# A change to a kernel

A Trainium2 kernel in Tile for eight cores. Each change is traced through the code before it is run; then its result is given, and at the end why.

## The inputs

From the reference program:

~~~python
kernel_name = 'mk_audio_tower_d1_tok_audfeat512_r4_236433'
~~~

The reference program's inputs, by name, type and shape, before any split over the cores:

~~~text
x: bfloat16 [16, 64, 750]
L0_tok_w1: bfloat16 [202, 808]
L0_tok_b1: bfloat16 [808]
L0_tok_w2: bfloat16 [808, 128]
L0_tok_b2: bfloat16 [128]
L0_attn_W_qkv: bfloat16 [128, 1536]
L0_attn_W_out: bfloat16 [512, 128]
L0_attn_b_out: bfloat16 [128]
L0_ffn_Wr: bfloat16 [128, 8]
L0_ffn_W1: bfloat16 [8, 128, 512]
L0_ffn_b1: bfloat16 [8, 512]
L0_ffn_W2: bfloat16 [8, 512, 128]
L0_ffn_b2: bfloat16 [8, 128]
~~~

## The kernel

This version passes the check below.

~~~python
import math
import ml_dtypes
import numpy as np
import concourse.bass as bass
from concourse import mybir
from concourse.kernels.custom_comms.mesh import tile_mesh_allgather_device
F32 = mybir.dt.float32
F16 = mybir.dt.float16
BF = mybir.dt.bfloat16
ALU = mybir.AluOpType
AF = mybir.ActivationFunctionType
AX = mybir.AxisListType.X
GROUPS = [list(range(8))]
TINY = 1e-9
KWAYS = 16
ROUNDS = 5
WARM = 4
FAR = 0.25
PASSES = 10
BRANCHERS = [mybir.EngineType.PE, mybir.EngineType.Activation, mybir.EngineType.DVE, mybir.EngineType.Pool, mybir.EngineType.SP]
def input_shard_spec():
    return {"x": (("core_a", "core_b", "hbm"), None, None)}
def _dft_table():
    n = np.arange(200)[:, None]
    k = np.arange(101)[None, :]
    ang = 2.0 * np.pi * ((n * k) % 200) / 200.0
    c, s = np.cos(ang), -np.sin(ang)
    s[:, 0] = 0.0
    s[:, 100] = 0.0
    full = np.stack([c, s], axis=1)
    hi = full.astype(np.float16)
    lo = (full - hi.astype(np.float64)).astype(np.float16)
    t = np.stack([hi, lo], axis=1).reshape(2, 100, 2, 2, 101)
    return np.ascontiguousarray(t.transpose(1, 0, 2, 3, 4))
def kernel(tc, ins, outs):
    nc = tc.nc
    out = outs[0]
    dft_d = nc.inline_tensor(_dft_table(), name="dft_const")
    id_d = nc.inline_tensor(np.eye(128, dtype=np.float32), name="ident_const")
    sel = np.zeros((128, 4, 128), np.float16)
    for p in range(128):
        m = (p % 64) // 2
        if m < 4:
            sel[p, m, :] = -1.0
    sel_d = nc.inline_tensor(sel, name="sel_const")
    small = np.zeros((128, 64), np.float32)
    small[:, 0] = np.arange(128) % 16 + 1
    small[:, 8:24] = np.arange(128)[:, None] % 16 == np.arange(16)[None, :]
    small[:, 24] = -0.5
    small[:, 25] = TINY
    small[:, 26] = math.e
    small[:, 27] = 0.5
    small[:, 30 : 30 + ROUNDS] = 2.0 / (KWAYS + 1.0) ** np.arange(1, ROUNDS + 1)
    small[:, 28] = np.arange(128) > 0
    small[:, 29] = np.arange(128) == 0
    zero_d = nc.inline_tensor(np.zeros((1, 4096), ml_dtypes.bfloat16), name="zero_const")
    small_d = nc.inline_tensor(small, name="small_const")
    ij = np.add.outer(np.arange(9), np.arange(9)).astype(np.float32)
    ij[0, 0] = 1e-30
    rec_d = nc.inline_tensor(np.tile((1.0 / ij).reshape(1, 81), (128, 1)).astype(np.float32), name="rec_const")
    with (
        tc.sbuf_pool(name="const", bufs=1) as cst,
        tc.sbuf_pool(name="work", bufs=2) as wk,
        tc.sbuf_pool(name="one", bufs=1) as one,
        tc.psum_pool(name="ps", bufs=1) as pp,
    ):
        def ps2(shape, dtype=F32):
            return pp.tile(shape, dtype, name="pwide", tag="pwide", bufs=2)
        def psr(shape, dtype=F32):
            return pp.tile(shape, dtype, name="prow", tag="prow", bufs=2)
        def ps1(shape, dtype=F32):
            return pp.tile(shape, dtype, name="pnarrow", tag="pnarrow", bufs=2)
        nc.scalar.preload_act_table_set("natural_log_exp_and_others")
        xt = one.tile([128, 800], BF, name="xt")
        nc.sync.dma_start(out=xt[:, 0:750], in_=ins["x"][:].rearrange("b c f -> (b c) f"))
        idf = cst.tile([128, 128], F32, name="idf")
        nc.scalar.dma_start(out=idf[:], in_=id_d[:, :])
        dft = cst.tile([100, 2, 2, 2, 101], F16, name="dft")
        nc.scalar.dma_start(out=dft[:], in_=dft_d[:])
        small = cst.tile([128, 64], F32, name="small")
        nc.scalar.dma_start(out=small[:], in_=small_d[:, :])
        w1t = cst.tile([102, 2, 808], BF, name="w1t")
        w1 = ins["L0_tok_w1"]
        nc.sync.dma_start(out=w1t[0:101, 0, :], in_=w1[0:101, :])
        nc.sync.dma_start(out=w1t[0:101, 1, :], in_=w1[101:202, :])
        nc.sync.dma_start(out=w1t[101:102, 0, :], in_=ins["L0_tok_b1"][:].unsqueeze(0))
        w2t = cst.tile([102, 8, 128], BF, name="w2t")
        nc.sync.dma_start(out=w2t[0:101, :, :], in_=ins["L0_tok_w2"][:].rearrange("(m p) d -> p m d", p=101))
        nc.sync.dma_start(out=w2t[101:102, 0, :], in_=ins["L0_tok_b2"][:].unsqueeze(0))
        wqkv = cst.tile([128, 1536], BF, name="wqkv")
        nc.sync.dma_start(out=wqkv[:], in_=ins["L0_attn_W_qkv"][:, :])
        wo = cst.tile([128, 4, 128], BF, name="wo")
        nc.sync.dma_start(out=wo[:], in_=ins["L0_attn_W_out"][:].rearrange("(m p) d -> p m d", p=128))
        rec = cst.tile([128, 81], F32, name="rec")
        nc.sync.dma_start(out=rec[:], in_=rec_d[:, :])
        sel = cst.tile([128, 4, 128], F16, name="sel")
        nc.sync.dma_start(out=sel[:], in_=sel_d[:])
        bout = cst.tile([128, 128], BF, name="bout")
        nc.sync.dma_start(out=bout[:], in_=ins["L0_attn_b_out"][:].partition_broadcast(128))
        wr = cst.tile([128, 8], BF, name="wr")
        nc.sync.dma_start(out=wr[:], in_=ins["L0_ffn_Wr"][:, :])
        wr0 = cst.tile([128, 8], BF, name="wr0")
        nc.sync.dma_start(out=wr0[:], in_=ins["L0_ffn_Wr"][0, :].partition_broadcast(128))
        fw1 = cst.tile([128, 8, 512], BF, name="fw1")
        nc.sync.dma_start(out=fw1[1:128], in_=ins["L0_ffn_W1"][:, 1:128, :].rearrange("e d f -> d e f"))
        nc.sync.dma_start(out=fw1[0:1], in_=ins["L0_ffn_b1"][:].unsqueeze(0))
        g1_0 = one.tile([128, 8, 4, 256], BF, name="g1_0")
        fw0 = g1_0[:, 0:4].rearrange("p a c t -> p (a c t)").rearrange("p (e f) -> p e f", e=8)
        nc.sync.dma_start(out=fw0[1:128], in_=ins["L0_ffn_W1"][:, 0, :].partition_broadcast(127))
        nc.sync.dma_start(out=fw0[0:1], in_=zero_d[:, :].rearrange("o (e f) -> o e f", e=8))
        fw2 = cst.tile([128, 8, 4, 128], BF, name="fw2")
        nc.sync.dma_start(out=fw2[:], in_=ins["L0_ffn_W2"][:].rearrange("e (p c) d -> p e c d", c=4))
        fb2 = cst.tile([8, 128], BF, name="fb2")
        nc.sync.dma_start(out=fb2[:], in_=ins["L0_ffn_b2"][:, :])
        nc.vector.memset(xt[:, 750:800], 0.0)
        ones_h = cst.tile([128, 128], F16, name="ones_h")
        nc.vector.memset(ones_h[:], 1.0)
        warm_in = cst.tile([128, 512], F16, name="warm_in")
        nc.vector.memset(warm_in[:], 1.0)
        def keep_warm(dst, n):
            for _ in range(n):
                nc.tensor.matmul(dst, ones_h[:], warm_in[:, 0 : dst.shape[1]], start=True, stop=True)
        idb = cst.tile([128, 128], BF, name="idb")
        nc.vector.tensor_copy(idb[:], idf[:])
        idh = cst.tile([128, 128], F16, name="idh")
        nc.vector.tensor_copy(idh[:], idf[:])
        featA = one.tile([102, 512], F16, name="featA")
        nc.gpsimd.memset(featA[:], 1.0)
        featB = one.tile([101, 512], F16, name="featB")
        h1T = one.tile([102, 8, 512], F16, name="h1T")
        nc.gpsimd.memset(h1T[:, 0, :], 1.0)
        ones_f = cst.tile([128, 128], F32, name="ones_f")
        nc.gpsimd.memset(ones_f[:], 1.0)
        t16 = [one.tile([128, 128], F16, name=f"t16_{u}") for u in range(4)]
        cnd = [one.tile([128, 8, 2, 9], F32, name=f"cnd_{u}") for u in range(4)]
        rst = cst.tile([128, 16, 9], F32, name="rst")
        nc.gpsimd.memset(rst[:], 1.0)
        nc.gpsimd.memset(rst[:, :, 0:1], 0.0)
        for u in range(4):
            nc.gpsimd.memset(t16[u][:], 0.0)
            nc.gpsimd.memset(cnd[u][:, :, 0, 0:1], -1.0)
            nc.gpsimd.memset(cnd[u][:, :, 1, 0:1], 0.0)
        nc.gpsimd.tensor_scalar_mul(w1t[0:101, 1, :], w1t[0:101, 1, :], -4.0)
        def ln_stats(src):
            st = wk.tile([128, 6], F32, name="st", tag="st", bufs=4)
            mv = wk.tile([128, 2], F32, name="mv", tag="mv", bufs=4)
            nc.vector.bn_stats(st[:], src)
            nc.vector.bn_aggr(mv[:], st[:])
            rs = wk.tile([128, 1], F32, name="rs", tag="rs", bufs=4)
            nc.gpsimd.tensor_scalar_add(rs[:], mv[:, 1:2], 1e-5)
            nc.gpsimd.tensor_tensor(rs[:], rs[:], small[:, 24:25], ALU.pow)
            return src, mv, rs
        def ln_apply(ln, dstT, room=False, ps=ps1):
            src, mv, rs = ln
            xn = wk.tile([128, 128], F16, name="xn", tag="xn", bufs=3)
            nc.vector.tensor_scalar(xn[:], src, mv[:, 0:1], rs[:], ALU.subtract, ALU.mult)
            pq = ps([128, 128], F16)
            nc.tensor.transpose(pq[:], xn[:], idh[:])
            if room:
                nc.scalar.activation(dstT, pq[:], AF.Identity, bias=small[:, 29:30], scale=small[:, 28:29])
            else:
                nc.scalar.copy(dstT, pq[:])
        hres = one.tile([128, 512], F32, name="hres")
        hatt = one.tile([128, 512], F32, name="hatt")
        far = one.tile([128, 32], F32, name="far")
        taus = one.tile([128, 32], F32, name="taus")
        xnT = one.tile([128, 512], F16, name="xnT")
        x2T = one.tile([128, 512], F16, name="x2T")
        wvT = cst.tile([128, 4, 128], BF, name="wvT")
        wvo = cst.tile([128, 2, 4, 128], F16, name="wvo")
        pdft, sqs, rs_, tt, qs = [], {}, {}, {}, {}
        def square(b):
            pd = pdft[b]
            sq = wk.tile([101, 2, 256], F32, name="sq", tag="sq")
            nc.scalar.activation(sq[:], pd[:], AF.Square, bias=small[0:101, 25:26])
            ss = wk.tile([101, 256], F32, name="ss", tag="pb")
            nc.vector.scalar_tensor_tensor(ss[:], sq[:, 0, :], 1e-18, sq[:, 1, :], ALU.max, ALU.add)
            lg = wk.tile([101, 256], F32, name="lg", tag="pa")
            nc.scalar.activation(lg[:], ss[:], AF.Ln)
            r = wk.tile([101, 256], F32, name="r", tag="r")
            nc.scalar.activation(r[:], lg[:], AF.Exp, scale=0.5)
            nc.gpsimd.tensor_copy(featA[0:101, b * 256 : b * 256 + 256], r[:])
            rs_[b] = r
        def half_angle(b):
            pd = pdft[b]
            den = wk.tile([101, 256], F32, name="den", tag="pd")
            ai = wk.tile([101, 256], F32, name="ai", tag="pc")
            nc.scalar.activation(ai[:], pd[:, 1, :], AF.Abs)
            nc.vector.tensor_tensor(den[:], ai[:], rs_[b][:], ALU.add)
            ld = wk.tile([101, 256], F32, name="ld", tag="pa")
            nc.scalar.activation(ld[:], den[:], AF.Ln)
            inv = wk.tile([101, 256], F32, name="inv", tag="pb")
            nc.scalar.activation(inv[:], ld[:], AF.Exp, scale=-1.0)
            return inv
        def tangent(b, inv):
            pd = pdft[b]
            t = wk.tile([101, 256], F32, name="t", tag="pd")
            nc.vector.scalar_tensor_tensor(t[:], pd[:, 0, :], TINY, inv[:], ALU.add, ALU.mult)
            q = wk.tile([101, 256], F32, name="q", tag="pc")
            nc.vector.tensor_scalar(q[:], pd[:, 1, :], 0.0, 0.5, ALU.is_ge, ALU.subtract)
            tt[b], qs[b] = t, q
        def angle(b):
            at = wk.tile([101, 256], F32, name="at", tag="pa")
            nc.scalar.activation(at[:], tt[b][:], AF.Arctan)
            nc.vector.scalar_tensor_tensor(featB[:, b * 256 : b * 256 + 256], at[:], math.pi / 4, qs[b][:], ALU.subtract, ALU.mult)
        def hidden(b, mh):
            cs = slice(b * 256, (b + 1) * 256)
            ph = ps2([101, 4, 256])
            for mm in range(4):
                ms = slice((mh * 4 + mm) * 101, (mh * 4 + mm + 1) * 101)
                nc.tensor.matmul(ph[:, mm, :], w1t[0:102, 0, ms], featA[:, cs], start=True, stop=False)
                nc.tensor.matmul(ph[:, mm, :], w1t[0:101, 1, ms], featB[:, cs], start=False, stop=True)
            nc.scalar.activation(h1T[0:101, mh * 4 : mh * 4 + 4, cs], ph[:], AF.Gelu)
        def embed(b):
            p2 = ps1([128, 2, 128])
            for t in range(2):
                ts_ = slice(b * 256 + t * 128, b * 256 + t * 128 + 128)
                for m in range(8):
                    k = 102 if m == 0 else 101
                    nc.tensor.matmul(p2[:, t, :], h1T[0:k, m, ts_], w2t[0:k, m, :], start=(m == 0), stop=(m == 7))
            return p2
        def norm1_stats(b, p2):
            lns = [ln_stats(p2[:, t, :]) for t in range(2)]
            nc.vector.tensor_tensor(
                hres[:, b * 256 : b * 256 + 256].rearrange("p (t d) -> p t d", t=2), p2[:],
                bout[:].unsqueeze(1).to_broadcast([128, 2, 128]), ALU.add)
            return lns
        def norm1(b, lns):
            for t in range(2):
                ln_apply(lns[t], xnT[:, b * 256 + t * 128 : b * 256 + t * 128 + 128], ps=psr)
        with tc.manual_schedule(engines={mybir.EngineType.PE, mybir.EngineType.DVE}):
            keep_warm(psr([128, 64])[:], 40)
            pt = ps1([100, 2, 4, 128], BF)
            for s in range(4):
                for kc in range(2):
                    nc.tensor.transpose(pt[:, kc, s, :], xt[:, s * 200 + kc * 100 : s * 200 + kc * 100 + 100], idb[:])
            xT = one.tile([100, 2, 2, 2, 64, 2], BF, name="xT")
            for b in range(2):
                for sh in range(2):
                    src = pt[:, :, 2 * sh : 2 * sh + 2, b * 64 : (b + 1) * 64]
                    dst = xT[:, :, b, :, :, sh]
                    if sh == 0:
                        nc.vector.tensor_copy(dst, src)
                    else:
                        nc.scalar.copy(dst, src)
            keep_warm(psr([128, 512])[:], 3)
            for b in range(2):
                pd = ps1([101, 2, 256])
                rhs = xT[:, :, b].rearrange("p k a c d -> p k (a c d)")
                for ri in range(2):
                    for i in range(4):
                        kc, hl = i // 2, i % 2
                        nc.tensor.matmul(pd[:, ri, :], dft[:, kc, hl, ri, :], rhs[:, kc, :], start=(i == 0), stop=(i == 3))
                pdft.append(pd)
            square(0)
            square(1)
            invs = [half_angle(0), half_angle(1)]
            keep_warm(psr([128, 512])[:], 9)
            pw = psr([128, 4, 128], BF)
            for m in range(4):
                nc.tensor.transpose(pw[:, m, :], wqkv[:, 1024 + m * 128 : 1152 + m * 128], idb[:])
            tangent(0, invs[0])
            nc.vector.tensor_copy(wvT[:], pw[:])
            tangent(1, invs[1])
            keep_warm(psr([128, 512])[:], 7)
            pv = ps2([128, 2, 4, 128])
            for m in range(4):
                for hf in range(2):
                    sl = slice(hf * 64, hf * 64 + 64)
                    nc.tensor.matmul(pv[:, hf, m, :], wvT[sl, m, :], wo[sl, m, :], start=True, stop=True)
            nc.vector.tensor_copy(wvo[:, 0], pv[:, 0])
            keep_warm(psr([128, 512])[:], 4)
            angle(0)
            angle(1)
            nc.vector.tensor_copy(wvo[:, 1], pv[:, 1])
            hidden(0, 0)
            hidden(0, 1)
            hidden(1, 0)
            hidden(1, 1)
            p2 = [embed(0), embed(1)]
            stats1 = [norm1_stats(b, p2[b]) for b in range(2)]
            norm1(0, stats1[0])
        w1u = cst.tile([128, 8, 512], F16, name="w1u")
        def fold(*es):
            for e in es:
                nc.gpsimd.tensor_tensor(w1u[:, e, :], fw1[:, e, :], fw0[:, e, :], ALU.subtract)
        ways_h = cst.tile([128, KWAYS], F16, name="ways_h")
        wrd = cst.tile([128, 8], F16, name="wrd")
        wrr = cst.tile([128, 128], F16, name="wrr")
        bnd = cst.tile([128, 1], F32, name="bnd")
        lgx = one.tile([128, 514], F32, name="lgx")
        def router_prep():
            nc.vector.tensor_copy(ways_h[:], small[:, 8 : 8 + KWAYS])
            nc.vector.tensor_tensor(wrd[:], wr[:], wr0[:], ALU.subtract)
            nc.vector.tensor_copy(wrr[:].rearrange("p (e k) -> p e k", k=16), wrd[:].unsqueeze(2).to_broadcast([128, 8, 16]))
            wsq = cst.tile([128, 8], F32, name="wsq")
            nc.vector.tensor_tensor(wsq[:], wr[:], wr[:], ALU.mult)
            wsr = cst.tile([128, 128], F32, name="wsr")
            nc.vector.tensor_copy(wsr[:].rearrange("p (e k) -> p e k", k=16), wsq[:].unsqueeze(2).to_broadcast([128, 8, 16]))
            return wsr
        def router_bound(wsr):
            pn = ps1([128, 1])
            nc.tensor.matmul(pn[:], wsr[:], ones_f[:, 0:1], start=True, stop=True)
            nc.vector.tensor_scalar(bnd[:], pn[:], 128.0 * 1.02, 1e-12, ALU.mult, ALU.add)
            nc.gpsimd.tensor_tensor(lgx[:, 512:513], bnd[:], small[:, 27:28], ALU.pow)
            nc.gpsimd.tensor_scalar_mul(lgx[:, 513:514], lgx[:, 512:513], -1.0)
        qT = one.tile([128, 4, 512], F16, name="qT")
        kT = one.tile([128, 4, 512], F16, name="kT")
        vp = one.tile([128, 2, 2, 8, 128], F16, name="vp")
        def att_qk(b):
            pq, pk = ps2([128, 4, 256]), ps2([128, 4, 256])
            for mp in range(2):
                for w0, p in ((0, pq), (512, pk)):
                    for m in (2 * mp, 2 * mp + 1):
                        nc.tensor.matmul(p[:, m, :], wqkv[:, w0 + m * 128 : w0 + m * 128 + 128], xnT[:, b * 256 : b * 256 + 256], start=True, stop=True)
            return pq, pk
        def att_qk_copy(b, pqk, k_engine):
            for mp in range(2):
                ms, cs = slice(2 * mp, 2 * mp + 2), slice(b * 256, b * 256 + 256)
                nc.scalar.mul(qT[:, ms, cs], pqk[0][:, ms], 0.125)
                if k_engine == "v":
                    nc.vector.tensor_copy(kT[:, ms, cs], pqk[1][:, ms])
                else:
                    nc.scalar.copy(kT[:, ms, cs], pqk[1][:, ms])
        def att_v(b):
            for t in range(2):
                pv = ps2([128, 8, 128])
                for hh in range(2):
                    nc.tensor.matmul(
                        pv[:, hh * 4 : hh * 4 + 4, :].rearrange("p a d -> p (a d)"),
                        xnT[:, b * 256 + t * 128 : b * 256 + t * 128 + 128],
                        wvo[:, hh].rearrange("p a d -> p (a d)"),
                        start=True, stop=True,
                    )
                nc.scalar.copy(vp[:, b, t], pv[:])
        class Unit:
            def __init__(self, u):
                self.u, self.b = u, u // 2
                self.c, self.t16 = cnd[u], t16[u]
                self.q, self.k = qT, kT
                self.pz = {}
            def cols(self):
                return self.queries()
            def keys(self, jt):
                return slice(self.b * 256 + jt * 128, self.b * 256 + jt * 128 + 128)
            def queries(self):
                return slice(self.u * 128, self.u * 128 + 128)
            def rows(self, r):
                mp, hf = r // 2, r % 2
                sl = slice(hf * 64, hf * 64 + 64)
                pz = psr([128, 2, 256])
                for mm in range(2):
                    m = mp * 2 + mm
                    nc.tensor.matmul(pz[:, mm, :], qT[sl, m, self.u * 128 : self.u * 128 + 128], kT[sl, m, self.b * 256 : self.b * 256 + 256], start=True, stop=True)
                self.pz[r] = pz
            def tops(self, r):
                mp, hf = r // 2, r % 2
                for mm in range(2):
                    g = hf * 4 + mp * 2 + mm
                    for a in range(2):
                        nc.vector.max(self.c[:, g, a, 1:9], self.pz[r][:, mm, a * 128 : a * 128 + 128])
            def cands(self):
                cum = wk.tile([128, 8, 2, 9], F32, name="cum", tag="cum")
                nc.vector.tensor_tensor_scan(
                    cum[:].rearrange("p g a i -> p (g a i)"), rst[:].rearrange("p g i -> p (g i)"),
                    self.c[:].rearrange("p g a i -> p (g a i)"), 0.0, ALU.mult, ALU.add)
                self.cb = wk.tile([128, 8, 81], F32, name="cb", tag="cb")
                cb4 = self.cb[:].rearrange("p g (i j) -> p g i j", j=9)
                nc.gpsimd.tensor_tensor(
                    cb4, cum[:, :, 0, :].unsqueeze(3).to_broadcast([128, 8, 9, 9]),
                    cum[:, :, 1, :].unsqueeze(2).to_broadcast([128, 8, 9, 9]), ALU.add)
                nc.gpsimd.tensor_tensor(self.cb[:], self.cb[:], rec[:].unsqueeze(1).to_broadcast([128, 8, 81]), ALU.mult)
            def start(self):
                self.tau = taus[:, self.u * 8 : self.u * 8 + 8]
                nc.vector.reduce_max(self.tau, self.cb[:], AX)
            def tau_rows(self, warm=0):
                self.tau_copy()
                self.tau_turn(warm)
            def tau_copy(self):
                view = self.t16[:].rearrange("p (h m l) -> p h m l", h=2, l=2)
                tv = self.tau.rearrange("p (h m) -> p h m", h=2)
                nc.vector.tensor_copy(view[:, :, 0:4, 0], tv)
                nc.vector.tensor_tensor(view[:, :, 0:4, 1], tv, view[:, :, 0:4, 0], ALU.subtract)
            def tau_turn(self, warm=0):
                ptau = ps1([128, 512])
                keep_warm(ptau[:, 128:512], warm)
                nc.tensor.matmul(ptau[:, 0:128], self.t16[:], idh[:], start=True, stop=True)
                self.tT = wk.tile([128, 128], F16, name="tT", tag="tT", bufs=4)
                nc.scalar.copy(self.tT[:], ptau[:, 0:128])
            def relu_pass(self, engines):
                self.aT = wk.tile([128, 2, 8, 128], F16, name="aT", tag="aT", bufs=3)
                for jt in range(2):
                    pz = ps2([128, 2, 4, 128])
                    for m in range(4):
                        for hf in range(2):
                            sl = slice(hf * 64, hf * 64 + 64)
                            nc.tensor.matmul(pz[:, hf, m, :], sel[sl, m, :], self.tT[sl, :], start=True, stop=False)
                        for hf in range(2):
                            sl = slice(hf * 64, hf * 64 + 64)
                            nc.tensor.matmul(pz[:, hf, m, :], self.k[sl, m, self.keys(jt)], self.q[sl, m, self.cols()], start=False, stop=True)
                    src = pz[:].rearrange("p h m i -> p (h m) i")
                    if engines[jt] == "a":
                        nc.scalar.activation(self.aT[:, jt], src, AF.Relu)
                    else:
                        nc.vector.tensor_scalar_max(self.aT[:, jt], src, 0.0)
            def marks(self):
                self.mk = wk.tile([128, 2, 8, 128], F16, name="mk", tag="mk")
                for jt in range(2):
                    nc.vector.tensor_single_scalar(self.mk[:, jt], self.aT[:, jt], 0.0, ALU.is_gt)
            def sums(self):
                self.psk = ps1([128, 2, 8])
                for w, src in ((0, self.aT), (1, self.mk)):
                    for g in range(8):
                        for jt in range(2):
                            nc.tensor.matmul(self.psk[:, w, g : g + 1], src[:, jt, g, :], ones_h[:, 0:1], start=(jt == 0), stop=(jt == 1))
            def newton(self, check=False):
                rk = wk.tile([128, 8], F32, name="rk", tag="rk")
                nc.vector.tensor_scalar_max(rk[:], self.psk[:, 1, :], 1.0)
                nc.vector.reciprocal(rk[:], rk[:])
                dl = wk.tile([128, 8], F32, name="dl", tag="dl")
                nc.vector.scalar_tensor_tensor(dl[:], self.psk[:, 0, :], -1.0, rk[:], ALU.add, ALU.mult)
                nc.vector.tensor_tensor(self.tau, self.tau, dl[:], ALU.add)
                if check:
                    nc.gpsimd.tensor_scalar_mul(rk[:], rk[:], FAR)
                    nc.gpsimd.tensor_tensor(far[:, self.u * 8 : self.u * 8 + 8], dl[:], rk[:], ALU.subtract)
            def values(self):
                self.po = ps1([128, 128])
                n = 0
                for jt in range(2):
                    for g in range(8):
                        nc.tensor.matmul(self.po[:], self.aT[:, jt, g, :], vp[:, self.b, jt, g, :], start=(n == 0), stop=(n == 15))
                        n += 1
            def norm(self):
                h = hatt[:, self.queries()]
                nc.vector.tensor_tensor(h, self.po[:], hres[:, self.queries()], ALU.add)
                self.ln = ln_stats(h)
            def finish(self):
                ln_apply(self.ln, x2T[:, self.queries()], True)
        class AnyUnit(Unit):
            def __init__(self, b, t):
                self.b, self.t, self.t16 = b, t, t16[0]
                self.tau = taus[:, bass.ds(b * 16 + t * 8, 8)]
                self.q = wk.tile([128, 4, 128], F16, name="qs", tag="qs")
                self.k = wk.tile([128, 4, 256], F16, name="ks", tag="ks")
                nc.scalar.copy(self.q[:], qT[:, :, self.queries()])
                nc.vector.tensor_copy(self.k[:], kT[:, :, bass.ds(b * 256, 256)])
            def keys(self, jt):
                return slice(jt * 128, jt * 128 + 128)
            def cols(self):
                return slice(0, 128)
            def queries(self):
                return bass.ds(self.b * 256 + self.t * 128, 128)
            def values(self):
                self.po = ps1([128, 128])
                for n in range(16):
                    jt, g = n // 8, n % 8
                    v = vp[:, bass.ds(self.b, 1), jt, g, :].rearrange("p o d -> p (o d)")
                    nc.tensor.matmul(self.po[:], self.aT[:, jt, g, :], v, start=(n == 0), stop=(n == 15))
        un = [Unit(u) for u in range(4)]
        ysb = one.tile([128, 8, 4, 128], BF, name="ysb")
        fw1v = w1u[:].rearrange("d e (p c) -> d e p c", c=4)
        g1 = [g1_0, {}]
        EARLY_UP, EARLY_DOWN = 4, 2
        def ffn_up(b, e):
            pf = ps2([128, 4, 256])
            for fc in range(4):
                nc.tensor.matmul(pf[:, fc, :], fw1v[:, e, :, fc], x2T[:, b * 256 : b * 256 + 256], start=True, stop=True)
            if b:
                g1[1][e] = wk.tile([128, 4, 256], BF, name="g1_1", tag="g1_1", bufs=5)
                dst = g1[1][e][:]
            else:
                dst = g1[0][:, e]
            nc.scalar.activation(dst, pf[:], AF.Gelu)
        def ffn_down(b, e, engine="a"):
            rest = ffn_down_begin(b, e)
            rest(engine)
        def ffn_down_begin(b, e):
            g = g1[1][e][:] if b else g1[0][:, e]
            py = psr([128, 2, 128])
            def token_tile(t):
                for fc in range(4):
                    nc.tensor.matmul(py[:, t, :], g[:, fc, t * 128 : t * 128 + 128], fw2[:, e, fc, :], start=(fc == 0), stop=(fc == 3))
            def rest(engine):
                token_tile(1)
                if engine:
                    down_copy(b, e, py, engine)
                return py
            token_tile(0)
            return rest
        def down_copy(b, e, py, engine):
            if engine == "a":
                nc.scalar.copy(ysb[:, e, b * 2 : b * 2 + 2], py[:])
            else:
                nc.vector.tensor_copy(ysb[:, e, b * 2 : b * 2 + 2], py[:])
        def logits(lo, hi):
            plr = ps1([128, hi - lo])
            nc.tensor.matmul(plr[:], wrr[:], x2T[:, lo:hi], start=True, stop=True)
            nc.vector.tensor_copy(lgx[:, lo:hi], plr[:])
        def at(u):
            return un[u] if 0 <= u < 4 else None
        with tc.manual_schedule(engines={mybir.EngineType.PE, mybir.EngineType.Activation, mybir.EngineType.DVE, mybir.EngineType.Pool}):
            pqk = att_qk(0)
            norm1(1, stats1[1])
            att_qk_copy(0, pqk, "v")
            for r in range(2):
                un[0].rows(r)
            un[0].tops(0)
            un[0].rows(2)
            un[0].tops(1)
            un[0].rows(3)
            att_qk_copy(1, att_qk(1), "a")
            un[0].tops(2)
            un[1].rows(0)
            un[0].tops(3)
            un[1].rows(1)
            un[0].cands()
            fold(0, 1, 2)
            att_v(0)
            un[1].tops(0)
            un[1].rows(2)
            un[1].tops(1)
            un[1].rows(3)
            att_v(1)
            un[1].tops(2)
            un[2].rows(0)
            isfar = one.tile([128, 32], F32, name="isfar")
            nfar = one.tile([128, 1], F32, name="nfar")
            anyfar = one.tile([1, 1], mybir.dt.int32, name="anyfar")
            def find_far():
                nc.vector.tensor_scalar(isfar[:], far[:], 0.0, None, ALU.is_gt, ALU.add, accum_out=nfar[:])
                pfar = ps1([1, 1])
                nc.tensor.matmul(pfar[:], nfar[:], ones_f[:, 0:1], start=True, stop=True)
                nc.vector.tensor_copy(anyfar[:], pfar[:])
            un[0].start()
            un[0].tau_rows(WARM)
            for w in range(4):
                A, B, G, C, D = at(w), at(w - 1), at(w - 2), at(w + 1), at(w + 2)
                A.relu_pass("aa")
                if w >= 2:
                    B.sums()
                    if w == 3:
                        un[0].finish()
                    B.newton(True)
                    B.tau_rows()
                    if C:
                        C.start()
                        C.tau_copy()
                    A.marks()
                    B.relu_pass("av")
                    if C:
                        C.tau_turn()
                    G.values()
                    G.norm()
                    if w == 2:
                        wsr = router_prep()
                    else:
                        router_bound(wsr)
                    continue
                if w == 0:
                    C.tops(3)
                    D.rows(1)
                    C.cands()
                    fold(3, 4)
                if B:
                    B.sums()
                if D:
                    D.tops(0)
                    D.rows(2)
                if B:
                    B.newton(True)
                    B.tau_rows()
                if D:
                    D.tops(1)
                    D.rows(3)
                A.marks()
                if B:
                    B.relu_pass("aa")
                D.tops(2)
                if w < 1:
                    un[3].rows(0)
                C.start()
                C.tau_rows(WARM)
                D.tops(3)
                if w < 1:
                    un[3].rows(1)
                D.cands()
                if w == 0:
                    fold(5, 6)
                if w == 1:
                    fold(7)
            un[3].sums()
            un[3].newton(True)
            un[3].tau_rows()
            un[1].finish()
            un[3].relu_pass("av")
            un[2].values()
            un[2].norm()
            ffn_up(0, 0)
            un[3].values()
            un[3].norm()
            ffn_up(0, 1)
            un[2].finish()
            find_far()
            ffn_up(0, 2)
            logits(0, 384)
            early = [ffn_down_begin(0, e)(None) for e in range(EARLY_DOWN)]
            flag = nc.values_load(anyfar[0:1, 0:1], engines=BRANCHERS, min_val=0, max_val=4096)
            un[3].finish()
            down_copy(0, 0, early[0], "v")
            logits(384, 512)
            down_copy(0, 1, early[1], "v")
            ffn_up(0, 3)
        with tc.If(flag > 0):
            with tc.For_i(0, 2, hint_engines=()) as lb, tc.For_i(0, 2, hint_engines=()) as lt_, tc.For_i(0, PASSES, hint_engines=()) as _:
                x = AnyUnit(lb, lt_)
                x.tau_rows()
                x.relu_pass("aa")
                x.marks()
                x.sums()
                x.newton()
                x.values()
                x.norm()
                x.finish()
            with tc.For_i(0, EARLY_UP, hint_engines=()) as e:
                pf = ps2([128, 4, 256])
                for fc in range(4):
                    nc.tensor.matmul(pf[:, fc, :], fw1v[:, bass.ds(e, 1), :, fc].rearrange("p o f -> p (o f)"), x2T[:, 0:256], start=True, stop=True)
                nc.scalar.activation(g1[0][:, bass.ds(e, 1)].rearrange("p o c t -> p (o c t)"), pf[:].rearrange("p c t -> p (c t)"), AF.Gelu)
            with tc.For_i(0, EARLY_DOWN, hint_engines=()) as e:
                py = psr([128, 2, 128])
                g = g1[0][:, bass.ds(e, 1)].rearrange("p o c t -> p (o c) t")
                for t in range(2):
                    for fc in range(4):
                        nc.tensor.matmul(py[:, t, :], g[:, fc, t * 128 : t * 128 + 128], fw2[:, bass.ds(e, 1), fc, :].rearrange("p o d -> p (o d)"), start=(fc == 0), stop=(fc == 3))
                nc.scalar.copy(ysb[:, bass.ds(e, 1), 0:2].rearrange("p o t d -> p (o t) d"), py[:])
            logits(0, 512)
        ex = one.tile([128, 514], F32, name="ex")
        with tc.collective(replica_groups=GROUPS, shared_outs=[ex[:]], sems=1) as cc:
            (recv,) = cc.sems
            inc = cc.remote_dma_broadcast_einops(ex[:], lgx[:], remote_sem=recv, rearrange="R (S k) t -> S (R k) t", sizes={"k": 16})
            cc.wait_inc(recv, inc, acquire=[ex[:]])
        lt = one.tile([128, 4, 8], F32, name="lt")
        mt = one.tile([128, 8], F32, name="mt")
        mr = one.tile([8, 1], F32, name="mr")
        md = one.tile([8, 8], F32, name="md")
        ed = one.tile([128, 4, 8], F32, name="ed")
        ms = one.tile([1, 16], F32, name="ms")
        ep = one.tile([128, 4, 8], F32, name="ep")
        def exp_begin(src, n):
            th_ = wk.tile([n, src.shape[1]], F32, name="th_", tag="th_")
            nc.scalar.activation(th_[:], src, AF.Tanh, scale=0.5)
            return th_
        def exp_end(dst, th_, n):
            dn = wk.tile([n, th_.shape[1]], F32, name="dn", tag="dn")
            nc.vector.tensor_scalar(dn[:], th_[:], -1.0, 1.0, ALU.mult, ALU.add)
            nc.vector.reciprocal(dn[:], dn[:])
            nc.vector.scalar_tensor_tensor(dst, th_[:], 1.0, dn[:], ALU.add, ALU.mult)
        sc = {}
        def token_logits():
            plt = ps1([128, 4, 8])
            for t in range(4):
                nc.tensor.matmul(plt[:, t, :], x2T[:, t * 128 : t * 128 + 128], wrd[:], start=True, stop=True)
            nc.vector.tensor_copy(lt[:], plt[:])
            nc.vector.reduce_max(mt[:], lt[:].rearrange("p t e -> p e t"), AX)
        def local_max():
            pm = ps1([8, 128])
            nc.tensor.transpose(pm[:], mt[:], idf[:])
            nc.vector.reduce_max(mr[:], pm[:], AX)
            nc.vector.tensor_scalar_mul(md[:], idf[0:8, 0:8], mr[:, 0:1])
        def numerators():
            pmb = ps1([128, 8])
            nc.tensor.matmul(pmb[:], ones_f[0:8, :], md[:], start=True, stop=True)
            nc.vector.tensor_tensor(ed[:], lt[:], pmb[:].unsqueeze(1).to_broadcast([128, 4, 8]), ALU.subtract)
            th_ = exp_begin(ed[:].rearrange("p t e -> p (t e)"), 128)
            nc.vector.tensor_copy(ms[:, 0:8], pmb[0:1, :])
            sc["local"] = th_
        def numerators_end():
            exp_end(ep[:].rearrange("p t e -> p (t e)"), sc["local"], 128)
        srch = {}
        def search_init():
            step = one.tile([128, ROUNDS], F32, name="step")
            nc.vector.tensor_scalar_mul(step[:], small[:, 30 : 30 + ROUNDS], ex[:, 512:513])
            th = wk.tile([128, 1], F32, name="th", tag="th")
            nc.vector.scalar_tensor_tensor(th[:], small[:, 0:1], step[:, 0:1], ex[:, 513:514], ALU.mult, ALU.add)
            srch.update(step=step, lo=ex[:, 513:514], th=th)
        def search_round(i, work, gap):
            step, lo = srch["step"], srch["lo"]
            jk = wk.tile([128, 512], F16, name="jk", tag="jk")
            ct = wk.tile([128, 1], F16, name="ct", tag="ct")
            with nc.allow_low_precision("counts up to 512 are exact in fp16"):
                nc.vector.tensor_scalar(jk[:], ex[:, 0:512], srch["th"][:, 0:1], None, ALU.is_ge, ALU.add, accum_out=ct[:])
            if i + 1 < ROUNDS:
                base = wk.tile([128, 1], F32, name="base", tag="base")
                nc.vector.scalar_tensor_tensor(base[:], small[:, 0:1], step[:, i + 1 : i + 2], lo, ALU.mult, ALU.add)
            gap()
            work()
            pc = ps1([128, KWAYS])
            nc.tensor.matmul(pc[:], ct[:, 0:1].to_broadcast([128, 128]), ways_h[:], start=True, stop=True)
            ge = wk.tile([128, KWAYS], F32, name="ge", tag="ge")
            ns = wk.tile([128, 1], F32, name="ns", tag="ns")
            nc.vector.tensor_scalar(ge[:], pc[:], 1023.5, None, ALU.is_ge, ALU.add, accum_out=ns[:])
            if i + 1 < ROUNDS:
                th = wk.tile([128, 1], F32, name="th", tag="th")
                nc.vector.scalar_tensor_tensor(th[:], ns[:], step[:, i : i + 1], base[:], ALU.mult, ALU.add)
                srch["th"] = th
            lo2 = wk.tile([128, 1], F32, name="lo", tag="lo")
            nc.vector.scalar_tensor_tensor(lo2[:], ns[:], step[:, i : i + 1], lo, ALU.mult, ALU.add)
            srch["lo"] = lo2[:]
        msg = one.tile([8, 16], F32, name="msg")
        def local_sums():
            sc["sums"] = ps1([1, 32])
            nc.tensor.matmul(sc["sums"][:], ones_f[:, 0:1], ep[:].rearrange("p t e -> p (t e)"), start=True, stop=True)
        def share_sums():
            nc.vector.reduce_sum(ms[:, 8:16], sc["sums"][:].rearrange("o (t e) -> o e t", e=8), AX)
            with tc.collective(replica_groups=GROUPS, shared_outs=[msg[:]], sems=1) as cc:
                (recv,) = cc.sems
                inc = cc.remote_dma_broadcast_einops(msg[:], ms[:], remote_sem=recv, repeat="R p c -> S (R p) c")
                cc.wait_inc(recv, inc, acquire=[msg[:]])
        ef = one.tile([128, 4, 8], F32, name="ef")
        gm = one.tile([8, 1], F32, name="gm")
        d = one.tile([8, 9], F32, name="d")
        sums8 = one.tile([8, 8], F32, name="sums8")
        pw_ = one.tile([8, 9], F32, name="pw_")
        sp = one.tile([8, 8], F32, name="sp")
        sm = one.tile([8, 1], F32, name="sm")
        md2 = one.tile([8, 8], F32, name="md2")
        def scale_turn():
            sc["pms"] = ps1([8, 2, 8])
            for i in range(2):
                nc.tensor.transpose(sc["pms"][:, i, :], msg[:, i * 8 : i * 8 + 8], idf[0:8, 0:8])
        def scale_exponents():
            pms = sc["pms"]
            nc.vector.reduce_max(gm[:], pms[:, 0, :], AX)
            nc.vector.tensor_scalar(d[:, 0:8], pms[:, 0, :], gm[:, 0:1], None, ALU.subtract)
            nc.vector.tensor_scalar(d[:, 8:9], mr[:], gm[:, 0:1], None, ALU.subtract)
            sc["th"] = exp_begin(d[:], 8)
            nc.vector.tensor_copy(sums8[:], pms[:, 1, :])
        def scale_total():
            exp_end(pw_[:], sc["th"], 8)
            nc.vector.tensor_tensor(sp[:], sums8[:], pw_[:, 0:8], ALU.mult)
        def scale_factors():
            nc.vector.reduce_sum(sm[:], sp[:], AX)
            nc.vector.reciprocal(sm[:], sm[:])
            nc.vector.tensor_scalar(md2[:], idf[0:8, 0:8], sm[:, 0:1], pw_[:, 8:9], ALU.mult, ALU.mult)
        def scale_numerators():
            pfb = ps1([128, 8])
            nc.tensor.matmul(pfb[:], ones_f[0:8, :], md2[:], start=True, stop=True)
            nc.vector.tensor_tensor(ef[:], ep[:], pfb[:].unsqueeze(1).to_broadcast([128, 4, 8]), ALU.mult)
        allt = one.tile([1, 8], F32, name="allt")
        def share_threshold():
            with tc.collective(replica_groups=GROUPS, shared_outs=[allt[:]], sems=1) as cc:
                (recv,) = cc.sems
                inc = cc.remote_dma_broadcast_einops(allt[:].rearrange("p (r c) -> p r c", c=1), srch["lo"][0:1, :], remote_sem=recv, repeat="R p c -> S p R c")
                cc.wait_inc(recv, inc, acquire=[allt[:]])
        wm = one.tile([128, 4, 8], F32, name="wm")
        wb = one.tile([128, 4, 8], F32, name="wb")
        wbh = one.tile([128, 4, 8], BF, name="wbh")
        wbT = one.tile([8, 4, 128], BF, name="wbT")
        mine = [one.tile([128, 2, 128], BF, name=f"mine{b}") for b in range(2)]
        every = [one.tile([128, 8, 256], BF, name=f"every{b}") for b in range(2)]
        dgs = {}
        def weights():
            pbt = ps1([128, 8])
            nc.tensor.matmul(pbt[:], ones_f[0:1, :], allt[:], start=True, stop=True)
            nc.vector.tensor_tensor(wm[:], lt[:], pbt[:].unsqueeze(1).to_broadcast([128, 4, 8]), ALU.is_ge)
            nc.vector.tensor_tensor(wb[:], wm[:], ef[:], ALU.mult)
            nc.vector.tensor_tensor(wbh[:], wm[:], ef[:], ALU.mult)
        def bias_weights():
            pbw = ps1([8, 4, 128], BF)
            for t in range(4):
                nc.tensor.transpose(pbw[:, t, :], wbh[:, t, :], idb[:])
            nc.scalar.copy(wbT[:], pbw[:])
        def diagonals(t):
            for e in (5, 0, 6, 1, 2, 7, 3, 4):
                dg = wk.tile([128, 128], BF, name="dg", tag="dg", bufs=32)
                if e == 5:
                    nc.gpsimd.tensor_scalar_mul(dg[:], idb[:], wb[:, t, e : e + 1])
                elif e > 5:
                    nc.scalar.mul(dg[:], idb[:], wb[:, t, e : e + 1])
                else:
                    nc.vector.tensor_scalar_mul(dg[:], idb[:], wb[:, t, e : e + 1])
                dgs[t, e] = dg
        def combine(b):
            pc2 = ps1([128, 2, 128])
            for t2 in range(2):
                t = b * 2 + t2
                for n, e in enumerate((0, 6, 1, 2, 7, 3, 4, 5)):
                    nc.tensor.matmul(pc2[:, t2, :], dgs[t, e][:], ysb[:, e, t, :], start=(n == 0), stop=False)
                nc.tensor.matmul(pc2[:, t2, :], wbT[:, t, :], fb2[:], start=False, stop=True)
            nc.vector.tensor_tensor(mine[b][:], pc2[:], hatt[:, b * 256 : b * 256 + 256].rearrange("p (t d) -> p t d", t=2), ALU.add)
        ups = [(0, e) for e in range(EARLY_UP, 8)] + [(1, e) for e in range(8)]
        downs = [(0, e) for e in range(EARLY_DOWN, 8)] + [(1, e) for e in range(8)]
        def up(n=1):
            for _ in range(n):
                ffn_up(*ups.pop(0))
        def down(engines):
            for engine in engines:
                ffn_down(*downs.pop(0), engine)
        halves = []
        def half_down():
            if halves:
                ffn_rest()
            else:
                halves.append(ffn_down_begin(*downs.pop(0)))
        def ffn_rest():
            if halves:
                halves.pop()("a")
        with tc.manual_schedule(engines={mybir.EngineType.PE, mybir.EngineType.Activation, mybir.EngineType.DVE}):
            token_logits()
            up()
            local_max()
            down("v")
            up()
            numerators()
            up()
            search_init()
            down("a")
            up()
            gaps = {0: numerators_end, 1: share_sums, 3: scale_exponents, 4: scale_total}
            for i in range(ROUNDS):
                search_round(i, ffn_rest, gaps.get(i, int))
                if i == 0:
                    local_sums()
                if i == 2:
                    scale_turn()
                if i == ROUNDS - 1:
                    share_threshold()
                    scale_factors()
                up()
                down("a")
                if i < ROUNDS - 1:
                    half_down()
            up()
            scale_numerators()
            down("a")
            up()
            down("a")
            up()
            weights()
            diagonals(0)
            down("a")
            bias_weights()
            diagonals(1)
            diagonals(2)
            combine(0)
            down("v" * len(downs))
            diagonals(3)
            combine(1)
        with tc.collective(replica_groups=GROUPS, shared_outs=[every[0][:], every[1][:]], sems=2) as cc:
            incs = []
            for b in range(2):
                incs.append(cc.remote_dma_broadcast_einops(
                    every[b][:], mine[b][:].rearrange("p t d -> p (t d)"), remote_sem=cc.sems[b], repeat="R p f -> S p R f"))
            for b in range(2):
                cc.wait_inc(cc.sems[b], incs[b], acquire=[every[b][:]])
        ov = out.rearrange("(r b) (p t) d -> p b r (t d)", r=8, b=2, t=2)
        for b in range(2):
            nc.sync.dma_start(out=ov[:, b, 0:4], in_=every[b][:, 0:4, :])
            nc.scalar.dma_start(out=ov[:, b, 4:8], in_=every[b][:, 4:8, :])
~~~

## The check

Each version is built for the chip and then run in the instruction-level simulator with its race detector on. The run must end, and the outputs must be finite and agree with the reference within bounds. A version can fail by a data race, a semaphore race, a deadlock, NaN or inf, wrong values, a read of memory that it has not written, or a refusal by the build. The simulator fills memory that was never written with NaN and refuses most reads of bytes that still belong to an earlier tile. Tile gives a tile its slot at its first write; tiles of one tag take their slots in the order in which the code first writes them, while other ready work may be reordered; a deadlock over slots is found when the kernel is built. The race detector takes semaphore waits and drains, with what follows from them, as order. Queue order serves between TensorE's matmuls and transposes, except in the row-tile case below; on another engine it does not order a compute instruction's write after an earlier compute instruction's read, whatever the distance. It also counts as data races, when nothing orders them, two engines on one PSUM bank and 32-partition quadrant, reads included; two matmuls from different row tiles of one tiling mode into one bank and quadrant; and two Pool instructions in which different Q7 cores both read or both write the same 16 partitions, the cores being counted from each operand's start partition. A wait on an engine's compute instruction covers its earlier compute instructions. Most reads of SBUF or PSUM bytes last written under another tensor's name are refused, padding included.

## Change 1, to the kernel above

~~~diff
--- before.py
+++ after.py
@@ -460,17 +460,21 @@
         ysb = one.tile([128, 8, 4, 128], BF, name="ysb")
         fw1v = w1u[:].rearrange("d e (p c) -> d e p c", c=4)
         g1 = [g1_0, {}]
-        EARLY_UP, EARLY_DOWN = 4, 2
+        EARLY_UP, EARLY_DOWN = 5, 2
         def ffn_up(b, e):
+            ffn_up_begin(b, e)()
+        def ffn_up_begin(b, e):
             pf = ps2([128, 4, 256])
             for fc in range(4):
                 nc.tensor.matmul(pf[:, fc, :], fw1v[:, e, :, fc], x2T[:, b * 256 : b * 256 + 256], start=True, stop=True)
-            if b:
-                g1[1][e] = wk.tile([128, 4, 256], BF, name="g1_1", tag="g1_1", bufs=5)
-                dst = g1[1][e][:]
-            else:
-                dst = g1[0][:, e]
-            nc.scalar.activation(dst, pf[:], AF.Gelu)
+            def gelu():
+                if b:
+                    g1[1][e] = wk.tile([128, 4, 256], BF, name="g1_1", tag="g1_1", bufs=8)
+                    dst = g1[1][e][:]
+                else:
+                    dst = g1[0][:, e]
+                nc.scalar.activation(dst, pf[:], AF.Gelu)
+            return gelu
         def ffn_down(b, e, engine="a"):
             rest = ffn_down_begin(b, e)
             rest(engine)
@@ -603,13 +607,15 @@
             find_far()
             ffn_up(0, 2)
             logits(0, 384)
+            last = ffn_up_begin(0, 3)
             early = [ffn_down_begin(0, e)(None) for e in range(EARLY_DOWN)]
             flag = nc.values_load(anyfar[0:1, 0:1], engines=BRANCHERS, min_val=0, max_val=4096)
             un[3].finish()
             down_copy(0, 0, early[0], "v")
             logits(384, 512)
             down_copy(0, 1, early[1], "v")
-            ffn_up(0, 3)
+            last()
+            ffn_up(0, 4)
         with tc.If(flag > 0):
             with tc.For_i(0, 2, hint_engines=()) as lb, tc.For_i(0, 2, hint_engines=()) as lt_, tc.For_i(0, PASSES, hint_engines=()) as _:
                 x = AnyUnit(lb, lt_)
@@ -814,7 +820,7 @@
             numerators()
             up()
             search_init()
-            down("a")
+            down("v")
             up()
             gaps = {0: numerators_end, 1: share_sums, 3: scale_exponents, 4: scale_total}
             for i in range(ROUNDS):
@@ -828,14 +834,12 @@
                     scale_factors()
                 up()
                 down("a")
-                if i < ROUNDS - 1:
+                if i < 2:
+                    up()
+                elif i < ROUNDS - 1:
                     half_down()
-            up()
             scale_numerators()
-            down("a")
-            up()
-            down("a")
-            up()
+            down("vavv")
             weights()
             diagonals(0)
             down("a")
~~~

### Trace

1. Hunks in diff order.
   - `EARLY_UP` goes from 4 to 5. This moves the start of `ups` and the trip count of the `For_i(0, EARLY_UP)` inside the `If`.
   - `ffn_up` is split: matmuls into a `pwide` tile now, Gelu when the closure is called. `g1_1` goes from 5 to 8 bufs.
   - `last = ffn_up_begin(0, 3)` is issued before the early downs. `last()` and `ffn_up(0, 4)` end the block.
   - The second `down` copies on VectorE instead of ScalarE.
   - Rounds 0 and 1 do an extra `up()` instead of `half_down()`. The tail becomes `scale_numerators()` then `down("vavv")`.

2. Does the work list still come out whole? `ups` holds (0,5..7) and (1,0..7), 11 entries. Calls: 4 before the rounds, 5 one per round, 2 extra in rounds 0 and 1, total 11. No pop meets an empty list and no expert is left over.

3. `downs` holds (0,2..7) and (1,0..7), 14 entries. Calls: 2 before the rounds, 5 in the rounds, half-downs after rounds 2 and 3 (2), `"vavv"` (4), one after `diagonals(0)`, total 14. The last `down("v" * len(downs))` is then an empty string. `ffn_rest` in rounds 0 to 2 finds `halves` empty and does nothing; in round 3 it closes the half begun after round 2, in round 4 the half begun after round 3. Every `ysb` block is written before `combine`.

4. Does each down follow its up? By hand:
   - Before the rounds: up (0,5), down (0,2), up (0,6), up (0,7), down (0,3), up (1,0).
   - Round 0: up (1,1), down (0,4), up (1,2). Round 1: up (1,3), down (0,5), up (1,4).
   - Round 2: up (1,5), down (0,6), half (0,7). Round 3: rest, up (1,6), down (1,0), half (1,1).
   - Round 4: rest, up (1,7), down (1,2). Then (1,3) to (1,6), and (1,7).
   Each key in `g1[1]` exists before `ffn_down_begin` looks it up. The first downs, (0,2) and (0,3), read slots filled in the earlier block.

5. Could the Gelu outputs run out of slots? Six batch-1 tiles, (1,0) to (1,5), are written before down (1,0) is issued; with 5 bufs the sixth would have waited on a down later in the same PE order. Here `bufs=8` holds all eight, so no `g1_1` write waits for a release.

6. Space for the three extra slots: 4×256×2 = 2048 B each, 6144 B in all. Summed with 32 B padding.
   - `const`: about 45,152 B (`fw1`, `fw2`, `w1u` at 8192 each are the large ones).
   - `one`: about 80,576 B (`g1_0` 16,384; `h1T`, `vp`, `ysb` and the pair of `every` 8192 each; `qT`, `kT` 4096 each).
   - `work`: 77,184 B: small statistics and `xn` 1152, `sq` 4096, `pa` to `pd` and `r` 10,240, `cum` and `cb` 6336, `tT` 1024, `aT` 12,288, `mk` 8192, `rk`/`dl` 128, `qs`/`ks` 6144, `g1_1` 16,384, `th_`/`dn` 512, search tiles 2496, `dg` 8192.
   Total 202,912 B. The Trainium skill's SBUF page gives about 208 KiB usable, 212,992 B, leaving about 9.8 KiB.

7. PSUM: `pwide` is 4 KiB × 2, four banks; `prow` two; `pnarrow` two; eight in all, unchanged. Does the held `last` tile block anything? `pwide` order is (0,0), (0,1), (0,2), (0,3), (0,4) on alternating slots. (0,3) waits for Gelu (0,1), already ahead on ScalarE. Between `last` and `last()` no other `pwide` tile is written: the early downs use `prow`, `finish` and `logits` use `pnarrow`. (0,4) waits for Gelu (0,2), which precedes `finish` on ScalarE. No cycle.

8. Is there a cycle through ScalarE? Its order is Gelu (0,2), the Identity of `un[3].finish()`, Gelu (0,3), Gelu (0,4). The Identity waits for a transpose issued after `last`'s matmuls, which wait on an earlier Gelu for their slot and on writers of their operands that lie earlier in code. The early `prow` tiles are freed by the VectorE copies, as the two `down_copy` lines stand before the `If`.

9. `last` reads `x2T[:, 0:256]`, written by `un[0].finish()` and `un[1].finish()`, and `fw1v[:, 3]`, written by `fold(3, 4)`. `ffn_up(0, 4)` reads expert 4 from the same fold. Both lie earlier in code.

10. Could Gelu overwrite `fw0` early? `fw0` is a view of `g1_0[:, 0:4]`, 4096 elements per partition, and the folds read it. The Gelu into index 3 is a write to the same tile after the folds, a WAR dependency that Tile tracks. Index 4 lies beyond the view.

11. The recovery branch rewrites `x2T`, then must redo every early up. `For_i(0, 5)` redoes 0 to 4, matching `ups` starting at 5. Early downs remain 0 and 1 on both sides. Their `pf` slot comes from the `pz` tiles of `relu_pass`, read earlier in the same branch, and their `py` slot from a tile whose readers are in the preceding block. Values stay right on both branches.

12. VectorE copies: does "v" for (0,3) stall? It sits behind `search_init`, which waits for `ex`. (0,5) needs that `prow` slot in round 1, while the PE's round 0 already needs `ex` through `ct`. The `ex` senders read `lgx`, produced before this block, so no core's send waits on this copy.

13. `share_sums` needs `local_sums`, issued in round 0 before the new `up`; `scale_turn` needs `msg` in round 2. The peers' sends depend on nothing later than round 1's gap. The extra ups use `pwide`, freed by Gelus that stand in the same order on ScalarE.

14. Tail: `md2` comes from `scale_factors` in round 4, before `scale_numerators`. In `"vavv"`, (1,5) waits for the VectorE copy of (1,3), which follows the `ef` multiply, whose matmul precedes on the PE. (1,6) waits for ScalarE's copy of (1,4). `weights` comes after all four on PE and VectorE alike. Consistent.

15. Operands: VectorE reads an fp32 PSUM tile and writes bf16 SBUF, legal under the PSUM page. Each `py` has one copier, with Tile's dependency between matmul and copy ordering the bank. ScalarE and VectorE write different `e` blocks of `ysb`.

16. Forecast: no fault followed through. The riskiest new access is the run of six live `g1_1` tiles before their first reader, closed by `bufs=8` with the space sum leaving room. The recovery branch is closed by the shared `EARLY_UP`. A pass is expected, with remaining doubt in the builder's exact space limit.

Verdict before the run: it passes the check (chance of passing: 90 in 100).

### Result

The version passed the check.

## Why change 1 passed

A near version deadlocked:

~~~text
concourse.bass_interp.DeadlockException: Deadlock detected!
Tile g1_1_1810 (needed by I-1811, InstActivation from kernel.py::476) is waiting for a slot of tag 'g1_1' (without tag= or offset=, a tile's tag is its name) of pool 'work' (bufs=5); all of that tag's slots are held by g1_1_1699, g1_1_1726, g1_1_1743, g1_1_1769, g1_1_1786.
Tile prow_1859 (needed by I-1860, InstMatmult from kernel.py::486) is waiting for a slot of tag 'prow' (without tag= or offset=, a tile's tag is its name) of pool 'ps' (bufs=2); all of that tag's slots are held by prow_1812, prow_1822.
If the tiles on a line above must be live at the same time, raise bufs= for their tag or give some of them another tag.
[cut]
~~~

From that version to this one:

~~~diff
--- before.py
+++ after.py
@@ -470,5 +470,5 @@
             def gelu():
                 if b:
-                    g1[1][e] = wk.tile([128, 4, 256], BF, name="g1_1", tag="g1_1", bufs=5)
+                    g1[1][e] = wk.tile([128, 4, 256], BF, name="g1_1", tag="g1_1", bufs=8)
                     dst = g1[1][e][:]
                 else:
~~~

`EARLY_UP` of 5, the added `up()` in rounds 0 and 1 and the `half_down()` calls dropped there together move the batch-1 ups ahead of the downs. By code order, tiles (1,0) to (1,6) of tag `g1_1` are all written before down (1,0), the first reader, in round 3. The line that keeps this right is `tag="g1_1", bufs=8`: eight experts, eight slots, so no Gelu of batch 1 ever waits for a release.

The near version differs only there, with `bufs=5`. Its message shows `g1_1_1810`, needed by activation I-1811, waiting while five earlier tiles hold every slot. By count that is the Gelu of (1,5) in round 2. The ScalarE order is fixed by `tc.manual_schedule`, so the copies of downs (0,6) and (0,7) stand behind it, and those two likely are `prow_1812` and `prow_1822`. Down (1,0), likely `prow_1859` at I-1860, then finds both `prow` slots held, yet only it could begin to free a `g1_1` slot. That closes the cycle.

The rule comes from the message and the stated slot behaviour: a tile takes its slot at first write, in code order, and a slot wait that only an instruction held up behind it could end is a deadlock found at build.

On a chip. No chip run of this version is shown, and a pass in the simulator leaves that open.

The trace in hindsight. The forecast was right, and step 5 decided it by the cause that the near version confirms. Its count is false: "Six batch-1 tiles, (1,0) to (1,5)" should be seven, (1,0) to (1,6), because round 3 calls `up()` before `down("a")`, as step 4 itself lists. Step 16 repeats it in "six live `g1_1` tiles"; eight slots cover seven too. Step 15 is false in "write different `e` blocks of `ysb`": block 5 is written by ScalarE for (0,5) and by VectorE for (1,5); it is the `b * 2 : b * 2 + 2` slices that differ. The sums of step 6 recount to 202,912 B, and the pass settles the doubt about space.

To carry over. When a software pipeline runs producers further ahead of consumers on fixed engine queues, list in code order the tiles of the tag written before the first tile's last reader, compare with `bufs`, and check whether a stalled write holds back copies that this reader's own PSUM slot needs.
